# A change to a kernel

A Trainium2 kernel in raw Bass. Each change is traced through the code before it is run; then its result is given, and at the end why.

## The inputs

From the reference program:

~~~python
kernel_name = 'mk_xattn_ffn_d1_seqx_r4_a8d2b6'
~~~

The reference program's inputs, by name, type and shape:

~~~text
x: float32 [16, 256, 256]
ctx_1024: float32 [16, 77, 256]
L0_xattn_w_q: float32 [256, 256]
L0_xattn_b_q: float32 [256]
L0_xattn_w_k: float32 [256, 256]
L0_xattn_b_k: float32 [256]
L0_xattn_w_v: float32 [256, 256]
L0_xattn_b_v: float32 [256]
L0_xattn_w_o: float32 [256, 256]
L0_xattn_b_o: float32 [256]
L0_ffn_router_w: float32 [256, 8]
L0_ffn_gate_w: float32 [8, 256, 1024]
L0_ffn_up_w: float32 [8, 256, 1024]
L0_ffn_down_w: float32 [8, 1024, 256]
~~~

## The kernel

This version passes the check below. Parts that the changes do not touch are left out, as marked.

~~~python
from contextlib import ExitStack
import numpy as np
import concourse.bass as bass
from concourse import mybir
from concourse.alu_op_type import AluOpType as ALU
F32 = mybir.dt.float32
F16 = mybir.dt.float16
I32 = mybir.dt.int32
U32 = mybir.dt.uint32
ACT = mybir.ActivationFunctionType
AX = mybir.AxisListType
P = 128
B, S, D = 16, 256, 256
KS = 77
H, DK = 16, 16
E, F = 8, 1024
T = B * S
KC = D // P
NT = S // P
FC = F // P
HG = 4
UNITS = NT * H // HG
VW = DK + 1
EPS = 1e-5
WS = 32.0
S_SCALE = 1.0 / (WS * WS * 4.0)
H_DOWN = 1.0 / 256.0
TS = 256
TILE = P
LEAST = 4
PAD = LEAST * TILE
TILES = 2 * T // TILE + LEAST * E
REGION = T + PAD
RW = D + E + 1
WCOLS = 3 * KC * F
PIECE = 512
PIECES = WCOLS // PIECE
EARLY_AT = (2, 6)
FIRST_WEIGHTS = (1, 2, 0)
PIECES_AT = (0, 2, 4, 6, 8, 10, 12)
PREPARING = 3
STEPS = 2
FS = FC // STEPS
RSQRT_SEED = 0x5F3759DF
LN_STEPS = 1 + 3 + 9 + 1
LOW_ON_ACT = (0, 1, 2, 3, 4, 5, 6)
ROUTE = 3
STAGES = 6
SCATTER = 2 * NT * 16
HEADS = P // DK
SPREAD = HEADS * 16
class At:
    def __init__(self, plus, reg=None, times=0):
        self.plus, self.reg, self.times = plus, reg, times
    def __add__(self, n):
        return At(self.plus + n, self.reg, self.times)
    def __sub__(self, n):
        return self + (-n)
    def value(self, per, k=0):
        n = per * self.plus + k
        return n if self.reg is None else self.reg * (per * self.times) + n
def after(eng, sem, value):
    if not isinstance(value, int) or value > 0:
        eng.wait_ge(sem, value)
def apart(eng, passed):
    eng.sem_inc(passed, 1)
def build(nc, x, ctx_t, w_q, b_q, w_k, b_k, w_v, b_v, w_o, b_o, router_w, gate_w, up_w, down_w, out):
    rows_dram = nc.dram_tensor("expert_rows", (E * REGION, RW), F32, kind="Internal").ap()
    x_tiles = x.rearrange("(b t p) d -> b p t d", t=NT, p=P)
    out_tiles = out[0:T, :].rearrange("(b t p) d -> b p t d", t=NT, p=P)
    with ExitStack() as stack:
        def sb(name, shape, dt=F32):
            return stack.enter_context(nc.sbuf_tensor(name, shape, dt))
        def bank(name):
            return stack.enter_context(nc.psum_tensor(name, [P, 512], F32))
        def sem(name):
            return stack.enter_context(nc.semaphore(name))
        ident = sb("ident", [P, P])
        ident16 = sb("ident16", [P, P], F16)
        before = sb("before", [P, P], F16)
        ones16 = sb("ones16", [P, P], F16)
        minus16 = sb("minus16", [P, P], F16)
        expert_i = sb("expert_i", [P, E], I32)
        expert_f = sb("expert_f", [P, E])
        region_i = sb("region_i", [P, E], I32)
        token_i = sb("token_i", [P, NT], I32)
        pads = sb("pads", [P, LEAST, RW])
        w_stage = sb("w_stage", [P, 4, KC, D])
        w_hi = sb("w_hi", [P, 4, KC, D], F16)
        w_lo = sb("w_lo", [P, 4, KC, D], F16)
        r_stage = sb("r_stage", [P, KC, E])
        r_hi = sb("r_hi", [P, KC, E], F16)
        r_lo = sb("r_lo", [P, KC, E], F16)
        bq = sb("bq", [P, KC])
        bk = sb("bk", [P, KC])
        bq32 = sb("bq32", [P, KC])
        bk32 = sb("bk32", [P, KC])
        bv = sb("bv", [KS, D])
        bv32 = sb("bv32", [KS, D])
        bo = sb("bo", [1, D])
        bo_wide = sb("bo_wide", [1, D])
        bo_parts = sb("bo_parts", [DK + DK + 1, D], F16)
        row_ones = sb("row_ones", [DK + DK + 1, P], F16)
        xin = sb("xin", [P, NT, D])
        xn = sb("xn", [P, NT, D])
        ln_stats = sb("ln_stats", [P, 2 * NT, 6])
        ln_mv = sb("ln_mv", [P, 2 * NT, 2])
# ... lines 108 to 134 left out
        x2t = sb("x2t", [P, KC, 2, S], F16)
        rows = sb("rows", [P, 2, NT, RW])
        expl = sb("expl", [P, NT, E])
        top = sb("top", [P, NT, E])
# ... lines 139 to 147 left out
        slot_f = sb("slot_f", [P, NT, 2])
        slot_u = sb("slot_u", [P, 2, NT, 2], U32)
        count_f = sb("count_f", [1, E])
        tiles_f = sb("tiles_f", [1, E])
# ... lines 152 to 179 left out
        ps_xt = banks[6][:, 0:KC * TILE].bitcast(F16).rearrange("p (c l s) -> p c l s", c=KC, l=2)
        passed = sem("passed")
        w_in = [sem(f"w_in{n}") for n in range(4)]
        r_in = sem("r_in")
# ... lines 184 to 203 left out
        k_part = sem("k_part")
        v_part = sem("v_part")
        kd_ready = sem("kd_ready")
        kd_clear = sem("kd_clear")
        s_made = sem("s_made")
        max_ready = sem("max_ready")
        shifted = sem("shifted")
        exp_ready = sem("exp_ready")
        p_turned = sem("p_turned")
        pt_hi_ready = sem("pt_hi_ready")
        p_rest = sem("p_rest")
        lo_by_act = sem("lo_by_act")
        lo_by_dve = sem("lo_by_dve")
        pv_made = sem("pv_made")
        inv_ready = sem("inv_ready")
        att_ready = sem("att_ready")
        at_turned = sem("at_turned")
        at_hi_ready = sem("at_hi_ready")
        at_lo_ready = sem("at_lo_ready")
        o_made = sem("o_made")
        bo_ready = sem("bo_ready")
        x2_ready = sem("x2_ready")
        x_summed = sem("x_summed")
        x2_summed = sem("x2_summed")
        ln = sem("ln")
        x2n_ready = sem("x2n_ready")
        x2_turned = sem("x2_turned")
        x2t_ready = sem("x2t_ready")
        logits_made = sem("logits_made")
        route = sem("route")
        route_w = sem("route_w")
        route_s = sem("route_s")
        ones_set = sem("ones_set")
        token_ready = sem("token_ready")
        shift_ready = sem("shift_ready")
        expl_ready = sem("expl_ready")
        both_ready = sem("both_ready")
        ranks_made = sem("ranks_made")
        cw_ready = sem("cw_ready")
        slots_ready = sem("slots_ready")
        row_hi_ready = sem("row_hi_ready")
        row_ready = sem("row_ready")
        scattered = sem("scattered")
        x2_out = sem("x2_out")
        counted = sem("counted")
        tables_ready = sem("tables_ready")
        pad_out = sem("pad_out")
        raw_in = sem("raw_in")
        raw_free = sem("raw_free")
        xg_turned = sem("xg_turned")
        xg_ready = sem("xg_ready")
        tail_kept = sem("tail_kept")
        gu_made = sem("gu_made")
        silu_ready = sem("silu_ready")
        h_ready = sem("h_ready")
        h_hi_ready = sem("h_hi_ready")
        h_lo_ready = sem("h_lo_ready")
        y_made = sem("y_made")
        meta_ready = sem("meta_ready")
        y_ready = sem("y_ready")
        added = sem("added")
        e_scaled = sem("e_scaled")
        e_hi_ready = sem("e_hi_ready")
        e_lo_ready = sem("e_lo_ready")
        block = stack.enter_context(nc.Block())
        def load_expert(eng, e):
            for m, w in enumerate((gate_w, up_w)):
                eng.dma_start(e_stage[:, m * KC * F:(m + 1) * KC * F].rearrange("p (c f) -> p c f", c=KC),
                              w[bass.ds(e, 1), :, :].rearrange("a (c p) f -> p (a c) f", p=P)).then_inc(e_in, 16)
            eng.dma_start(e_stage[:, 2 * KC * F:].rearrange("p (c d) -> p c d", c=FC),
                          down_w[bass.ds(e, 1), :, :].rearrange("a (c p) d -> p (a c) d", p=P)).then_inc(e_in, 16)
        def spread_key(eng, par, h):
            own = slice(h * DK, (h + 1) * DK)
            eng.dma_start(k_diag[own, par, :, :, h, :], k_parts[own]).then_inc(kd_ready, 16)
        def batches(eng, body, in_between=None):
            for first in range(STAGES):
                body(*[At(first - stage) if first >= stage else None for stage in range(STAGES)])
            with eng.Fori(0, (B - STAGES) // 2) as k:
                for odd in range(2):
                    body(*[At(STAGES + odd - stage, k, 2) for stage in range(STAGES)])
            if in_between:
                in_between()
            for first in range(B, B + STAGES - 1):
                body(*[At(first - stage) if first - stage < B else None for stage in range(STAGES)])
        def early_pieces(n):
            first, end = EARLY_AT
            per = PIECES // (end - first)
            if n and n.reg is None and first <= n.plus < end:
                return range((n.plus - first) * per, (n.plus - first + 1) * per)
            return ()
        def unit(c, b, a, u):
            at, v = (c, u + UNITS) if u < 0 else (b, u) if u < UNITS else (a, u - UNITS)
            return (at, v) if at else None
        def low_done(eng, i, u):
            back, v = divmod(u, UNITS)
            on_act = v in LOW_ON_ACT
            done = [w for w in range(v + 1) if (w in LOW_ON_ACT) == on_act]
            per = len(LOW_ON_ACT) if on_act else UNITS - len(LOW_ON_ACT)
            after(eng, lo_by_act if on_act else lo_by_dve, i.value(per, per * back + len(done)))
        def of_act(u):
            return len([w for w in LOW_ON_ACT if w <= u])
        def pieces_at(j, s):
            n = j * STEPS + s
            return range(PIECES_AT[n], PIECES_AT[n + 1])
        def tile_count(eng, e):
            return eng.value_load(tiles_i[0:1, e:e + 1], min_val=LEAST, max_val=T // TILE)
        @block.sync
        def _(sp):
            weights = (w_q, w_k, w_v, w_o)
            def load_weight(n):
                sp.dma_start(w_stage[:, n, :, :], weights[n].rearrange("(c p) e -> p c e", p=P)).then_inc(w_in[n], 16)
# ... lines 315 to 325 left out
            def load_a(j):
                after(sp, xn_ready, j.value(NT))
                sp.dma_start(xin[:], x_tiles[bass.ds(j.value(1), 1)].rearrange("a p t d -> p (a t) d")).then_inc(x_in, 16)
                after(sp, cx_lo_ready, j.value(1))
                sp.dma_start(cx[:], ctx_t[bass.ds(j.value(1), 1)].rearrange("a (c p) k -> p (a c) k", p=P)).then_inc(cx_in, 16)
            def store_c(j):
                after(sp, x2_ready, j.value(1, 1))
                sp.dma_start(out_tiles[bass.ds(j.value(1), 1)].rearrange("a p t d -> p (a t) d"), x2[:]).then_inc(x2_out, 16)
            def load_c(j):
                after(sp, x2_ready, j.value(1))
                sp.dma_start(xres[:], x_tiles[bass.ds(j.value(1), 1)].rearrange("a p t d -> p (a t) d")).then_inc(xres_in, 16)
            def spread_keys(j, heads=range(HEADS)):
                after(sp, k_part, j.value(2, 2))
                apart(sp, passed)
                after(sp, s_made, j.value(UNITS, -UNITS))
                apart(sp, passed)
                for h in heads:
                    spread_key(sp, j.plus % 2, h)
            def round_of(j):
                load_a(j)
                spread_keys(j - 1)
                store_c(j - 3)
                load_c(j - 2)
            load_a(At(1))
            sp.wait_ge(kd_clear, 2)
            spread_keys(At(0), range(HEADS // 2))
            load_expert(sp, 0)
            load_a(At(2))
            spread_keys(At(1))
            round_of(At(3))
            with sp.Fori(0, (B - 4) // 2) as k:
                for odd in range(2):
                    round_of(At(4 + odd, k, 2))
            spread_keys(At(B - 1))
            for j in range(B - 3, B):
                store_c(At(j))
                if j + 1 < B:
                    load_c(At(j + 1))
            def pad_expert(e):
                at = sp.value_load(pad_i[0:1, e:e + 1], min_val=0, max_val=E * REGION - PAD)
                sp.dma_start(rows_dram[bass.ds(at, PAD), :].rearrange("(s p) w -> p s w", p=P),
                             pads[:]).then_inc(pad_out, 16)
            sp.wait_ge(tables_ready, 3)
            sp.wait_ge(const_ready, 9)
            pad_expert(0)
            sp.wait_ge(scattered, SCATTER * B)
            sp.wait_ge(pad_out, 16)
            sp.dma_start(raw[:], rows_dram[0:TILE, :]).then_inc(raw_in, 16)
            first = 0
            for e in range(E):
                n = tile_count(sp, e)
                if e + 1 < E:
                    pad_expert(e + 1)
                with sp.Fori(1, n) as j:
                    at = sp.snap(e * REGION + j * TILE)
                    sp.wait_ge(raw_free, first + j)
                    apart(sp, passed)
                    sp.dma_start(raw[:], rows_dram[bass.ds(at, TILE), :]).then_inc(raw_in, 16)
                first = sp.snap(first + n)
                if e + 1 < E:
                    sp.wait_ge(raw_free, first)
                    apart(sp, passed)
                    sp.wait_ge(pad_out, (e + 2) * 16)
                    sp.dma_start(raw[:], rows_dram[(e + 1) * REGION:(e + 1) * REGION + TILE, :]).then_inc(raw_in, 16)
            sp.wait_ge(raw_in, first * 16)
            apart(sp, passed)
            sp.wait_ge(x2_out, 16 * B)
            sp.wait_ge(added, first * 16 + 16)
            apart(sp, passed)
        @block.tensor
        def _(pe):
            def three(dst, a_hi, a_lo, b_hi, b_lo, chunks, ends=True):
                for c in range(chunks):
                    pe.matmul(dst, a_hi(c), b_hi(c), start=c == 0, stop=False)
                    pe.matmul(dst, a_hi(c), b_lo(c), start=False, stop=False)
                    mm = pe.matmul(dst, a_lo(c), b_hi(c), start=False, stop=ends and c == chunks - 1)
                return mm
            def first_use(j, sem, value):
                if j.reg is None and j.plus == 0:
                    pe.wait_ge(sem, value)
            def turn_x(j):
                after(pe, xn_ready, j.value(NT, NT))
                after(pe, kv_full, j.value(KC + 1, KC + 1))
                for t in range(NT):
                    for c in range(KC):
                        mm = pe.transpose(ps_a[:, c * S + t * P:c * S + (t + 1) * P], xn[:, t, c * P:(c + 1) * P], ident[:])
                mm.then_inc(xt_turned, 1)
            def project_kv(j):
# ... lines 414 to 430 left out
            def score(i, par, u):
                t, v = divmod(u, UNITS // NT)
                m, half = divmod(v, 2)
                if u == 0:
                    after(pe, q_lo_ready, i.value(KC, KC))
# ... lines 436 to 441 left out
            def turn_probs(i, u):
                after(pe, exp_ready, i.value(UNITS, u + 1))
                low_done(pe, i, u - 2)
                for h in range(HG):
                    mm = pe.matmul(ps_probs[u % 2][0:KS, h * P:(h + 1) * P], probs[:, u % 2, h, :], ident[:], is_transpose=True,
                                   start=h == 0, stop=h == HG - 1)
                mm.then_inc(p_turned, 1)
            def take_high(i, u):
                after(pe, pt_hi_ready, i.value(UNITS, u + 1))
                pe.matmul(ps_probs[u % 2][0:KS, :], minus16[0:KS, 0:KS], pt_hi[:, u % 2, :],
                          start=False, stop=True, skip_group_check=True).then_inc(p_rest, 1)
            def weigh_values(i, par, u):
                t, v = divmod(u, UNITS // NT)
                if u == 0:
                    after(pe, v_part, i.value(2, 2))
# ... lines 457 to 465 left out
            def turn_att(j):
                after(pe, att_ready, j.value(NT, NT))
                after(pe, x2_ready, j.value(1))
                for t in range(NT):
                    for c in range(KC):
                        mm = pe.transpose(ps_c[:, c * S + t * P:c * S + (t + 1) * P], att[:, t, c * P:(c + 1) * P], ident[:])
                mm.then_inc(at_turned, 1)
# ... lines 473 to 482 left out
            def turn_x2(r, par):
                after(pe, row_ready, r.value(2, 2))
                after(pe, slots_ready, r.value(1))
                parts = rows[:, par, :, 0:D].bitcast(F16)
                for c in range(KC):
                    for l in range(2):
                        for t in range(NT):
                            mm = pe.transpose(ps_x2t[:, c, l, t * P:(t + 1) * P],
                                              parts[:, t, l * D + c * P:l * D + (c + 1) * P], ident16[:])
                mm.then_inc(x2_turned, 1)
# ... lines 493 to 500 left out
            def ranks(r):
                after(pe, both_ready, r.value(1, 1))
                pe.matmul(ps_ranks[0], before[:], both16[:, 0, :], start=True, stop=True)
                pe.matmul(ps_ranks[1], before[:], both16[:, 1, :], start=True, stop=False)
                pe.matmul(ps_ranks[1], ones16[:], both16[:, 0, :], start=False, stop=True)
                pe.matmul(ps_ranks[2], ones16[:], both16[:, 0, :], start=True, stop=False)
                pe.matmul(ps_ranks[2], ones16[:], both16[:, 1, :], start=False, stop=True).then_inc(ranks_made, 1)
            pe.wait_ge(const_ready, 9)
            def body(n, a, b, c, r, z):
                extra = {0: [(z, ranks)],
                         1: [(a, turn_x), (c, turn_att)],
                         2: [(a, project_q)],
                         3: [(c, project_o)],
                         4: [(r, lambda r: turn_x2(r, r.plus % 2))],
                         5: [(r, router)],
                         7: [(n, project_kv)]}
                for u in range(UNITS):
                    if at := unit(c, b, a, u + 2):
                        score(at[0], at[0].plus % 2, at[1])
                    if (at := unit(c, b, a, u - 1)) and at[1] in LOW_ON_ACT:
                        take_high(*at)
                    if at := unit(c, b, a, u - 2):
                        weigh_values(at[0], at[0].plus % 2, at[1])
                    if b:
                        turn_probs(b, u)
                    for at, stage in extra.get(u, []):
                        if at:
                            stage(at)
            batches(pe, body)
            def turn_rows(g):
                pe.wait_ge(raw_in, g * 16 + 16)
                parts = raw[:, 0:D].bitcast(F16)
                for c in range(KC):
                    for l in range(2):
                        mm = pe.transpose(ps_xt[:, c, l, :], parts[:, l * D + c * P:l * D + (c + 1) * P], ident16[:])
                mm.then_inc(xg_turned, 1)
# ... lines 537 to 583 left out
        def _(act):
            def split_weight(n):
                act.wait_ge(w_in[n], 16)
                act.activation(w_hi[:, n, :, :], w_stage[:, n, :, :], ACT.Copy, scale=WS).then_inc(w_hi_ready, 1)
            def split_later():
                split_weight(3)
                act.wait_ge(r_in, 80)
                act.activation(r_hi[:], r_stage[:], ACT.Copy, scale=WS).then_inc(w_hi_ready, 1)
                act.wait_ge(bias_ready, 6)
            def spread_half():
                act.wait_ge(kd_clear, 2)
                act.wait_ge(k_part, 2)
                for h in range(HEADS // 2, HEADS):
                    spread_key(act, 0, h)
            for n in FIRST_WEIGHTS:
                split_weight(n)
            def split_x(j):
                after(act, xt_turned, j.value(1, 1))
                after(act, q_made, j.value(1))
                act.activation(xt_hi[:].rearrange("p c s -> p (c s)"), ps_a[:], ACT.Copy).then_inc(xt_hi_ready, 1)
            def split_q(j, par):
                after(act, q_made, j.value(1, 1))
                after(act, s_made, j.value(UNITS, -UNITS))
                for m in range(KC):
                    act.activation(q_hi[:, par, m, :], ps_a[:, m * S:(m + 1) * S], ACT.Identity,
                                   bias=bq32[:, m:m + 1]).then_inc(q_hi_ready, 1)
            def exponentials(i, u):
                after(act, shifted, i.value(UNITS, u + 1))
                act.activation(probs[:, u % 2, :, :], probs[:, u % 2, :, :], ACT.Exp, scale=S_SCALE).then_inc(exp_ready, 1)
            def split_probs(i, u):
                after(act, p_turned, i.value(UNITS, u + 1))
                after(act, pv_made, i.value(UNITS, u - 1))
                act.activation(pt_hi[:, u % 2, :], ps_probs[u % 2][0:KS, :], ACT.Copy).then_inc(pt_hi_ready, 1)
            def split_att(j):
                after(act, at_turned, j.value(1, 1))
                after(act, o_made, j.value(1))
                act.activation(at_hi[:].rearrange("p c s -> p (c s)"), ps_c[:], ACT.Copy).then_inc(at_hi_ready, 1)
            def copy_x2(r):
                after(act, x2_turned, r.value(1, 1))
                act.activation(x2t[:].rearrange("p c l s -> p (c l s)"), ps_x2t[:].rearrange("p c l s -> p (c l s)"),
                               ACT.Copy).then_inc(x2t_ready, 1)
            def split_weights(e, parity, n):
                cols = slice(n * PIECE, (n + 1) * PIECE)
                act.activation(e_hi[:, parity, cols], e_stage[:, cols], ACT.Copy, scale=WS).then_inc(e_hi_ready, 1)
            def router_exp(r):
                after(act, shift_ready, r.value(1, 1))
                act.activation(expl[:], expl[:], ACT.Exp, scale=1.0 / WS).then_inc(expl_ready, 1)
            def low_probs(i, u):
                after(act, p_rest, i.value(len(LOW_ON_ACT), of_act(u)))
                act.activation(pt_lo[:, u % 2, :], ps_probs[u % 2][0:KS, :], ACT.Copy).then_inc(lo_by_act, 1)
            def norm(j, which, src, dst, used, per, ready, m):
                after(act, ln, m.value(LN_STEPS, LN_STEPS))
                after(act, used, j.value(per))
                for t in range(NT):
                    at = which * NT + t
                    act.activation(dst[:, t, :], src[:, t, :], ACT.Identity, bias=ln_bias[:, at:at + 1],
                                   scale=ln_rstd[:, at:at + 1]).then_inc(ready, 1)
            def body(n, a, b, c, r, z):
                m = a or (r and r + 3)
                first = a and a.reg is None and a.plus == 0
                second = a and a.reg is None and a.plus == 1
                extra = {0: [(a and not second, lambda _: norm(a, 0, xin, xn, xt_turned, 1, xn_ready, m)),
                             (first, lambda _: split_later())],
                         1: [(a, split_x), (c, split_att), (first, lambda _: spread_half())],
                         2: [(r, lambda j: norm(j, 1, x2, x2n, row_ready, 2, x2n_ready, m))],
                         3: [(a, lambda j: split_q(j, j.plus % 2)),
                             (first, lambda _: norm(n, 0, xin, xn, xt_turned, 1, xn_ready, n))],
                         4: [(r, copy_x2)],
                         7: [(r, router_exp)]}
                for u in range(UNITS):
                    if (at := unit(c, b, a, u - 1)) and at[1] in LOW_ON_ACT:
                        low_probs(*at)
                    if at := unit(c, b, a, u + 1):
                        exponentials(*at)
                    if b:
                        split_probs(b, u)
                    for at, stage in extra.get(u, []):
                        if at:
                            stage(at)
            def load_next():
                act.wait_ge(e_lo_ready, PIECES)
                load_expert(act, 1)
            batches(act, body, load_next)
            def silu_step(g, s):
                act.wait_ge(gu_made, g * STEPS + (s + 1))
                act.activation(g_act[:, s, :], ps_gate[s][:], ACT.Silu, scale=1.0 / WS).then_inc(silu_ready, 1)
                act.wait_ge(h_ready, g * STEPS + (s + 1))
                act.activation(h_hi[:, s * FS:(s + 1) * FS, :].rearrange("p f t -> p (f t)"), h_full[:, s, :],
                               ACT.Copy).then_inc(h_hi_ready, 1)
# ... lines 673 to 693 left out
        def _(dve):
            def twos(ap):
                return ap.unsqueeze(2)
            def low_weight(k, n):
                dve.wait_ge(w_hi_ready, k)
                dve.scalar_tensor_tensor(w_lo[:, n, :, :].rearrange("p c e -> p (c e)"),
                                         w_stage[:, n, :, :].rearrange("p c e -> p (c e)"), WS,
                                         w_hi[:, n, :, :].rearrange("p c e -> p (c e)"), ALU.mult, ALU.subtract).then_inc(w_lo_ready, 1)
            def prepare():
                dve.memset(ln_mv[:], 0.0).then_inc(bias_ready, 1)
                dve.memset(bo_parts[:], 0.0).then_inc(bo_ready, 1)
                dve.memset(row_ones[:], WS).then_inc(bo_ready, 1)
                dve.wait_ge(bias_ready, 1)
            def prepare_first():
# ... lines 708 to 713 left out
                for full, scaled in ((bq, bq32), (bk, bk32), (bv, bv32)):
                    dve.tensor_scalar(scaled[:], full[:], WS, None, ALU.mult).then_inc(bias_ready, 1)
                dve.tensor_scalar(bo_wide[:], bo[:], WS, None, ALU.mult).then_inc(bo_ready, 1)
                dve.wait_ge(bias_ready, 6)
            def prepare_later():
# ... lines 719 to 725 left out
            def sum_x(j, which, src, come, per, ready):
                after(dve, come, j.value(per, per))
                for t in range(NT):
                    ins = dve.bn_stats(ln_stats[:, which * NT + t, :], src[:, t, :])
                ins.then_inc(ready, 1)
            def statistics(m, n, c):
                cols = slice(0 if n else NT, 2 * NT if c else NT)
                var, tmp, rstd, bias, mv = ln_var[:, cols], ln_tmp[:, cols], ln_rstd[:, cols], ln_bias[:, cols], ln_mv[:, cols, :]
                done = 0
                def step(ins):
                    nonlocal done
                    ins.then_inc(ln, 1)
                    done += 1
                def settle():
                    after(dve, ln, m.value(LN_STEPS, done))
                if n:
                    after(dve, x_summed, n.value(1, 1))
                if c:
                    after(dve, x2_summed, c.value(1, 1))
                apart(dve, passed)
                for at in range(2 * NT)[cols]:
                    ins = dve.bn_aggr(ln_mv[:, at, :], ln_stats[:, at, :])
                step(ins)
                yield
                settle()
                step(dve.tensor_scalar(var, mv[:, :, 1], EPS, None, ALU.add))
                yield
                settle()
                step(dve.tensor_scalar(tmp.bitcast(I32), var.bitcast(I32), 1, None, ALU.logical_shift_right))
                yield
                settle()
                if n:
                    after(dve, xn_ready, n.value(NT))
                if c:
                    after(dve, x2n_ready, c.value(NT))
                step(dve.tensor_scalar(rstd.bitcast(I32), tmp.bitcast(I32), -1.0, float(RSQRT_SEED), ALU.mult, ALU.add))
                for _ in range(3):
                    yield
                    settle()
                    step(dve.tensor_tensor(tmp, rstd, rstd, ALU.mult))
                    yield
                    settle()
                    step(dve.scalar_tensor_tensor(tmp, tmp, -0.5, var, ALU.mult, ALU.mult))
                    yield
                    settle()
                    step(dve.scalar_tensor_tensor(rstd, tmp, 1.5, rstd, ALU.add, ALU.mult))
                yield
                settle()
                step(dve.scalar_tensor_tensor(bias, mv[:, :, 0], -1.0, rstd, ALU.mult, ALU.mult))
                assert done == LN_STEPS
            def low_x(j):
                after(dve, xt_hi_ready, j.value(1, 1))
                dve.tensor_tensor(xt_lo[:].rearrange("p c s -> p (c s)"), ps_a[:], xt_hi[:].rearrange("p c s -> p (c s)"),
                                  ALU.subtract).then_inc(xt_lo_ready, 1)
            def full_kv(j):
                after(dve, kv_made, j.value(1, 1))
                after(dve, k_part, j.value(2))
                after(dve, v_part, j.value(2))
                for m in range(KC):
                    dve.tensor_scalar(k_full[:, m, :], ps_a[:, m * KS:(m + 1) * KS], bk32[:, m:m + 1], None,
                                      ALU.add).then_inc(kv_full, 1)
                dve.tensor_tensor(v_full[:], ps_a[0:KS, KC * KS:KC * KS + D], bv32[:], ALU.add).then_inc(kv_full, 1)
            def high_rows(r, par):
                after(dve, x2n_ready, r.value(NT, NT))
                after(dve, scattered, r.value(SCATTER, -SCATTER))
                dve.tensor_copy(rows[:, par, :, 0:D].bitcast(F16)[:, :, 0:D], x2n[:]).then_inc(row_hi_ready, 1)
            def low_q(j, par):
                after(dve, q_hi_ready, j.value(KC, KC))
                for m in range(KC):
                    dve.scalar_tensor_tensor(q_lo[:, par, m, :], ps_a[:, m * S:(m + 1) * S], bq32[:, m:m + 1],
                                             q_hi[:, par, m, :], ALU.add, ALU.subtract).then_inc(q_lo_ready, 1)
            def scores(u):
                return ps_score[u % 2][:, 0:HG * KS].rearrange("p (h k) -> p h k", h=HG)
            def maximum(i, u):
                after(dve, s_made, i.value(UNITS, u + 1))
                dve.tensor_reduce(row_max[:, u % 2, :], scores(u), AX.X, ALU.max).then_inc(max_ready, 1)
            def shift(i, u):
                after(dve, max_ready, i.value(UNITS, u + 1))
                after(dve, p_turned, i.value(UNITS, u - 1))
                dve.tensor_tensor(probs[:, u % 2, :, :], scores(u), twos(row_max[:, u % 2, :]).broadcast_to([P, HG, KS]),
                                  ALU.subtract).then_inc(shifted, 1)
            def low_probs(i, u):
                after(dve, pt_hi_ready, i.value(UNITS, u + 1))
                dve.tensor_tensor(pt_lo[:, u % 2, :], ps_probs[u % 2][0:KS, :], pt_hi[:, u % 2, :],
                                  ALU.subtract).then_inc(lo_by_dve, 1)
            def normalize(i, t):
                heads = ps_att[:, 0:H * VW].rearrange("p (h w) -> p h w", h=H)
                after(dve, pv_made, i.value(UNITS, (t + 1) * UNITS // NT))
                dve.reciprocal(inv_sum[:], heads[:, :, DK]).then_inc(inv_ready, 1)
                after(dve, inv_ready, i.value(NT, t + 1))
                after(dve, at_turned, i.value(1))
                dve.tensor_tensor(att[:, t, :].rearrange("p (h w) -> p h w", h=H), heads[:, :, 0:DK],
                                  twos(inv_sum[:]).broadcast_to([P, H, DK]), ALU.mult).then_inc(att_ready, 1)
            def low_att(j):
                after(dve, at_hi_ready, j.value(1, 1))
                dve.tensor_tensor(at_lo[:].rearrange("p c s -> p (c s)"), ps_c[:], at_hi[:].rearrange("p c s -> p (c s)"),
                                  ALU.subtract).then_inc(at_lo_ready, 1)
            def residual(j):
                after(dve, o_made, j.value(1, 1))
                after(dve, xres_in, j.value(16, 16))
                after(dve, x2_out, j.value(16))
                after(dve, x2n_ready, j.value(NT))
                dve.scalar_tensor_tensor(x2[:].rearrange("p t d -> p (t d)"), ps_c[:], 1.0 / (WS * WS),
                                         xres[:].rearrange("p t d -> p (t d)"), ALU.mult, ALU.add).then_inc(x2_ready, 1)
            def wide(ap):
                return ap.unsqueeze(2).broadcast_to([P, NT, E])
            def route_top(r):
                done = 0
                def step(ins):
                    nonlocal done
                    ins.then_inc(route, 1)
                    done += 1
                def settle():
                    after(dve, route, r.value(ROUTE, done))
                after(dve, logits_made, r.value(1, 1))
                apart(dve, passed)
                for t in range(NT):
                    ins = dve.max(top[:, t, :], ps_logits[:, t, :])
                step(ins)
                yield
                settle()
                dve.tensor_tensor(expl[:], ps_logits, wide(top[:, :, 0]), ALU.subtract).then_inc(shift_ready, 1)
                apart(dve, passed)
                for t in range(NT):
                    ins = dve.max_index(top_at[:, t, :], top[:, t, :], ps_logits[:, t, :])
                step(ins)
                yield
                settle()
                step(dve.tensor_tensor(pick[:], expert_f[:].unsqueeze(1).unsqueeze(2).broadcast_to([P, NT, 2, E]),
                                       top_at[:, :, 0:2].unsqueeze(3).broadcast_to([P, NT, 2, E]), ALU.is_equal))
                yield
                settle()
                dve.tensor_tensor(both16[:], pick[:, :, 0, :], pick[:, :, 1, :], ALU.add).then_inc(both_ready, 1)
            def combine_weights(r, par):
                after(dve, expl_ready, r.value(1, 1))
                done = 0
                def step(ins):
                    nonlocal done
                    ins.then_inc(route_w, 1)
                    done += 1
# ... lines 866 to 874 left out
                after(dve, route_w, r.value(3, done))
                after(dve, row_ready, r.value(2, 2))
                dve.tensor_tensor(rows[:, par, :, D:D + E], weight[:], expl[:], ALU.mult).then_inc(cw_ready, 1)
            def take_slots(r, par):
                after(dve, ranks_made, r.value(1, 1))
                done = 0
                def step(ins):
                    nonlocal done
                    ins.then_inc(route_s, 1)
                    done += 1
                def settle():
                    after(dve, route_s, r.value(4, done))
# ... lines 887 to 889 left out
                step(dve.tensor_tensor(next_row[:], ps_ranks[NT], next_row[:], ALU.add))
                yield
                settle()
                step(dve.tensor_tensor(slot_of[:], pick[:], slot[:].unsqueeze(2).broadcast_to([P, NT, 2, E]), ALU.mult))
                yield
                settle()
                step(dve.tensor_reduce(slot_f[:], slot_of[:], AX.X, ALU.add))
                yield
                settle()
                dve.tensor_copy(slot_u[:, par, :, :], slot_f[:]).then_inc(slots_ready, 1)
            def low_weights(e, parity, n):
                cols = slice(n * PIECE, (n + 1) * PIECE)
                dve.wait_ge(e_hi_ready, e * PIECES + (n + 1))
                dve.scalar_tensor_tensor(e_lo[:, parity, cols], e_stage[:, cols], WS, e_hi[:, parity, cols],
                                         ALU.mult, ALU.subtract).then_inc(e_lo_ready, 1)
            def body(n, a, b, c, r, z):
                m = n or (c and c + 3)
                under_way = []
                def between():
                    for chain in under_way:
                        next(chain, None)
                def finish(chain):
                    for _ in chain:
                        pass
                def start(chain):
                    under_way.append(chain)
                if n and not b:
                    filling(n, a)
                    return
                weights_chain = combine_weights(z, z.plus % 2) if z else None
                slots_chain = take_slots(z, z.plus % 2) if z else None
                inner = {2: [(a, low_x)],
                         3: [(n, lambda j: sum_x(j, 0, xin, x_in, 16, x_summed)),
                             (r, lambda j: high_rows(j, j.plus % 2))],
                         4: [(c, residual)]}
                outer = {0: [(a, full_kv)],
                         1: [(c, lambda j: normalize(j, 1))],
                         2: [(c, low_att)],
                         4: [(c, lambda j: sum_x(j, 1, x2, x2_ready, 1, x2_summed)), (a, lambda j: low_q(j, j.plus % 2)),
                             (m, lambda j: start(statistics(j, n, c)))],
                         5: [(b, lambda j: normalize(j, 0))],
                         6: [(z, lambda j: finish(weights_chain)), (z, lambda j: finish(slots_chain))]}
                starts = {1: [(z, lambda j: start(weights_chain))],
                          2: [(z, lambda j: start(slots_chain))],
                          7: [(r, lambda j: start(route_top(j)))]}
                for u in range(UNITS):
                    for at, stage in starts.get(u, []):
                        if at:
                            stage(at)
                    following = unit(c, b, a, u + 1)
                    if following:
                        maximum(*following)
                        between()
                    if (at := unit(c, b, a, u - 1)) and at[1] not in LOW_ON_ACT:
                        low_probs(*at)
                        between()
                    for at, stage in inner.get(u, []):
                        if at:
                            stage(at)
                            between()
                    if following:
                        shift(*following)
                        between()
                    for at, stage in outer.get(u, []):
                        if at:
                            stage(at)
                            between()
                while under_way:
                    under_way = [chain for chain in under_way if next(chain, False) is None]
            def filling(n, a):
                if not a:
                    prepare()
                    sum_x(n, 0, xin, x_in, 16, x_summed)
                    for _ in statistics(n, n, None):
                        pass
                    prepare_first()
                    return
                full_kv(a)
                prepare_later()
                low_x(a)
                sum_x(n, 0, xin, x_in, 16, x_summed)
                for _ in statistics(n, n, None):
                    pass
                low_q(a, a.plus % 2)
                maximum(a, 0)
                shift(a, 0)
            batches(dve, body)
            dve.wait_ge(slots_ready, B)
            done = 0
            def step(ins):
                nonlocal done
                ins.then_inc(counted, 1)
                done += 1
                dve.wait_ge(counted, done)
# ... lines 984 to 988 left out
            dve.tensor_copy(pad_i[:], next_row[0:1, :]).then_inc(tables_ready, 1)
            dve.tensor_scalar(rest_i[:], tiles_f[:, E - 1:E], -1.0, None, ALU.add).then_inc(tables_ready, 1)
            def take_rows(g):
                dve.wait_ge(xg_turned, g + 1)
                after(dve, gu_made, g * STEPS)
                dve.tensor_copy(xg[:], ps_xt).then_inc(xg_ready, 1)
                after(dve, tail_kept, g)
                dve.tensor_copy(tail_in[:], raw[:, D:RW]).then_inc(raw_free, 1)
            def keep_tail(g):
                dve.wait_ge(raw_free, g + 1)
                after(dve, meta_ready, g * 2)
                dve.tensor_copy(tail[:], tail_in[:]).then_inc(tail_kept, 1)
            def finish(g, e):
                dve.wait_ge(added, g * 16)
                dve.wait_ge(tail_kept, g)
                dve.tensor_copy(tok_row[:], tail[:, E:E + 1].bitcast(U32)).then_inc(meta_ready, 1)
                dve.tensor_copy(w_row[:], tail[:, e:e + 1]).then_inc(meta_ready, 1)
                dve.wait_ge(meta_ready, g * 2)
                dve.wait_ge(y_made, g)
                dve.tensor_scalar(y_sb[:], ps_y[:, 0:D], w_row[:], 8.0 / WS, ALU.mult, ALU.mult).then_inc(y_ready, 1)
            def combine(g, s):
                dve.wait_ge(silu_ready, g * STEPS + (s + 1))
                dve.scalar_tensor_tensor(h_full[:, s, :], ps_up[s][:], H_DOWN, g_act[:, s, :],
                                         ALU.mult, ALU.mult).then_inc(h_ready, 1)
            def low_h(g, s):
                dve.wait_ge(h_hi_ready, g * STEPS + (s + 1))
                dve.tensor_tensor(h_lo[:, s * FS:(s + 1) * FS, :].rearrange("p f t -> p (f t)"), h_full[:, s, :],
                                  h_hi[:, s * FS:(s + 1) * FS, :].rearrange("p f t -> p (f t)"), ALU.subtract).then_inc(h_lo_ready, 1)
            def tile(g, e, e_before, goes_on, pieces=((), ())):
                combine(g, 0)
                if e_before is not None:
                    finish(g, e_before)
                low_h(g, 0)
# ... lines 1022 to 1033 left out
            for e in range(E):
                n = tile_count(dve, e)
                prepare = PREPARING if e + 1 < E else 1
                for j in range(prepare):
                    before_it = e if j else e - 1 if e else None
                    tile(first + j if e == 0 else dve.snap(first + j), e, before_it, True,
                         [pieces_at(j, s) for s in range(STEPS)] if e + 1 < E else ((), ()))
# ... lines 1041 to 1048 left out
        def _(pool):
# ... lines 1050 to 1065 left out
            pool.iota(region_i[:], pattern=[[REGION, E]], base=0, channel_multiplier=0).then_inc(const_ready, 1)
            pool.iota(token_i[:], pattern=[[P, NT]], base=0, channel_multiplier=1).then_inc(const_ready, 1)
            pool.iota(pads[:, :, RW - 1].bitcast(I32), pattern=[[0, LEAST]], base=T, channel_multiplier=1).then_inc(const_ready, 1)
            for par in range(2):
                pool.memset(v_parts[:, par, 0, :, DK:VW], 1.0).then_inc(ones_set, 1)
                pool.memset(v_parts[:, par, 1, :, DK:VW], 0.0).then_inc(ones_set, 1)
            def clear_keys():
                for par in range(2):
                    pool.memset(k_diag[:, par].rearrange("p l c h k -> p (l c h k)"), 0.0).then_inc(kd_clear, 1)
                pool.wait_ge(const_ready, 9)
                pool.wait_ge(ones_set, 4)
                pool.dma_start(out[T:T + TS, :].rearrange("(s p) d -> p s d", p=P), pads[:, 0:TS // P, 0:D]).then_inc(added, 16)
            def split_expert(pieces):
                pool.wait_ge(e_in, 48)
                for n in pieces:
                    cols = slice(n * PIECE, (n + 1) * PIECE)
                    pool.tensor_scalar(e_stage[:, cols], e_stage[:, cols], WS, None, ALU.mult).then_inc(e_scaled, 1)
                    pool.wait_ge(e_scaled, n + 1)
                    pool.tensor_copy(e_hi[:, 0, cols], e_stage[:, cols]).then_inc(e_hi_ready, 1)
                    pool.wait_ge(e_hi_ready, n + 1)
                    pool.tensor_tensor(e_lo[:, 0, cols], e_stage[:, cols], e_hi[:, 0, cols], ALU.subtract).then_inc(e_lo_ready, 1)
            def split_cx(j):
                after(pool, cx_in, j.value(16, 16))
                after(pool, kv_made, j.value(1))
                apart(pool, passed)
                pool.tensor_copy(cx_hi[:], cx[:]).then_inc(cx_hi_ready, 1)
                after(pool, cx_hi_ready, j.value(1, 1))
                pool.tensor_tensor(cx_lo[:], cx[:], cx_hi[:], ALU.subtract).then_inc(cx_lo_ready, 1)
            def split_kv(j, par):
                after(pool, kv_full, j.value(KC + 1, KC + 1))
                after(pool, kd_ready, j.value(SPREAD))
                apart(pool, passed)
                pool.tensor_copy(k_parts[:, 0, :, :], k_full[:]).then_inc(k_part, 1)
                after(pool, k_part, j.value(2, 1))
                pool.tensor_tensor(k_parts[:, 1, :, :], k_full[:], k_parts[:, 0, :, :], ALU.subtract).then_inc(k_part, 1)
                after(pool, pv_made, j.value(UNITS, -UNITS))
                v_heads = v_full[:].rearrange("k (h w) -> k h w", h=H)
                apart(pool, passed)
                pool.tensor_copy(v_parts[:, par, 0, :, 0:DK], v_heads).then_inc(v_part, 1)
                after(pool, v_part, j.value(2, 1))
                pool.tensor_tensor(v_parts[:, par, 1, :, 0:DK], v_heads, v_parts[:, par, 0, :, 0:DK], ALU.subtract).then_inc(v_part, 1)
            def make_rows(j, par):
                after(pool, scattered, j.value(SCATTER, -SCATTER))
                parts = rows[:, par, :, 0:D].bitcast(F16)
                apart(pool, passed)
                pool.tensor_copy(rows[:, par, :, RW - 1].bitcast(I32), token_i[:]).then_inc(row_ready, 1)
                after(pool, row_hi_ready, j.value(1, 1))
                after(pool, row_ready, j.value(2, 1))
                pool.tensor_tensor(parts[:, :, D:2 * D], x2n[:], parts[:, :, 0:D], ALU.subtract).then_inc(row_ready, 1)
                pool.tensor_scalar(token_i[:], token_i[:], float(S), None, ALU.add).then_inc(token_ready, 1)
                after(pool, token_ready, j.value(1, 1))
            def scatter(r, par):
                after(pool, row_ready, r.value(2, 2))
                after(pool, cw_ready, r.value(1, 1))
                after(pool, slots_ready, r.value(1, 1))
                apart(pool, passed)
                for t in range(NT):
                    for k in range(2):
                        pool.indirect_dma_start(rows_dram, bass.IndirectOffsetOnAxis(slot_u[:, par, t, k:k + 1], 0),
                                                rows[:, par, t, :], None).then_inc(scattered, 16)
            def body(n, a, b, c, r, z):
                if a:
                    split_kv(a, a.plus % 2)
                if r:
                    make_rows(r, r.plus % 2)
                if n:
                    split_cx(n)
                if not a:
                    if n:
                        clear_keys()
                if z:
                    scatter(z, z.plus % 2)
                if pieces := early_pieces(n):
                    split_expert(pieces)
            batches(pool, body)
            pool.wait_ge(x2_out, 16 * B)
            pool.wait_ge(tables_ready, 3)
            total = 0
            for e in range(E):
                total = pool.snap(total + tile_count(pool, e))
            with pool.Fori(0, total) as g:
                pool.wait_ge(added, g * 16 + 16)
                pool.wait_ge(y_ready, g + 1)
                apart(pool, passed)
                pool.indirect_dma_start(out, bass.IndirectOffsetOnAxis(tok_row[:], 0),
                                        y_sb[:], None, compute_op=ALU.add).then_inc(added, 16)
def kernel(**inputs):
    import concourse.bacc as bacc
    from concourse.bass_utils import run_bass_kernel_spmd
    g = {n: np.asarray(a) for n, a in inputs.items()}
    turned = lambda a: np.ascontiguousarray(np.swapaxes(a, -1, -2))
    columns = lambda a: a.reshape(KC, P).T
    arrays = {
        "x": np.ascontiguousarray(g["x"].reshape(T, D)),
        "ctx_t": turned(g["ctx_1024"]),
        "w_q": turned(g["L0_xattn_w_q"]), "b_q": columns(g["L0_xattn_b_q"]),
        "w_k": turned(g["L0_xattn_w_k"]), "b_k": columns(g["L0_xattn_b_k"]),
        "w_v": turned(g["L0_xattn_w_v"]), "b_v": g["L0_xattn_b_v"],
        "w_o": turned(g["L0_xattn_w_o"]), "b_o": g["L0_xattn_b_o"],
        "router_w": g["L0_ffn_router_w"], "gate_w": g["L0_ffn_gate_w"],
        "up_w": g["L0_ffn_up_w"], "down_w": g["L0_ffn_down_w"],
    }
    nc = bacc.Bacc("TRN2", target_bir_lowering=False, num_devices=1)
    arrays = {f"in_{n}": np.ascontiguousarray(a) for n, a in arrays.items()}
    args = [nc.dram_tensor(n, a.shape, mybir.dt.from_np(a.dtype), kind="ExternalInput").ap() for n, a in arrays.items()]
    args.append(nc.dram_tensor("out_0", (T + TS, D), F32, kind="ExternalOutput").ap())
    build(nc, *args)
    result = run_bass_kernel_spmd(nc, [arrays], core_ids=[0])
    return result.results[0]["out_0"][0:T].reshape(B, S, D)
~~~

## The check

Each version is built for the chip and then run in the instruction-level simulator with its race detector on. The run must end, and the outputs must be finite and agree with the reference within bounds. A version can fail by a data race, a semaphore race, a deadlock, NaN or inf, wrong values, a read of memory that it has not written, or a refusal by the build. The simulator fills memory that was never written with NaN and refuses most reads of bytes that still belong to an earlier tile.

## Change 1, to the kernel above

~~~diff
--- before.py
+++ after.py
@@ -62,6 +62,8 @@
 def after(eng, sem, value):
     if not isinstance(value, int) or value > 0:
         eng.wait_ge(sem, value)
+def same_parity(j):
+    return At(j.plus // 2, j.reg, j.times // 2)
 def apart(eng, passed):
     eng.sem_inc(passed, 1)
 def build(nc, x, ctx_t, w_q, b_q, w_k, b_k, w_v, b_v, w_o, b_o, router_w, gate_w, up_w, down_w, out):
@@ -243,7 +245,7 @@
         slots_ready = sem("slots_ready")
         row_hi_ready = sem("row_hi_ready")
         row_ready = sem("row_ready")
-        scattered = sem("scattered")
+        scattered = [sem("scattered_even"), sem("scattered_odd")]
         x2_out = sem("x2_out")
         counted = sem("counted")
         tables_ready = sem("tables_ready")
@@ -368,7 +370,8 @@
             sp.wait_ge(tables_ready, 3)
             sp.wait_ge(const_ready, 9)
             pad_expert(0)
-            sp.wait_ge(scattered, SCATTER * B)
+            for par in range(2):
+                sp.wait_ge(scattered[par], SCATTER * B // 2)
             sp.wait_ge(pad_out, 16)
             sp.dma_start(raw[:], rows_dram[0:TILE, :]).then_inc(raw_in, 16)
             first = 0
@@ -787,7 +790,7 @@
                 dve.tensor_tensor(v_full[:], ps_a[0:KS, KC * KS:KC * KS + D], bv32[:], ALU.add).then_inc(kv_full, 1)
             def high_rows(r, par):
                 after(dve, x2n_ready, r.value(NT, NT))
-                after(dve, scattered, r.value(SCATTER, -SCATTER))
+                after(dve, scattered[par], same_parity(r).value(SCATTER))
                 dve.tensor_copy(rows[:, par, :, 0:D].bitcast(F16)[:, :, 0:D], x2n[:]).then_inc(row_hi_ready, 1)
             def low_q(j, par):
                 after(dve, q_hi_ready, j.value(KC, KC))
@@ -929,8 +932,7 @@
                              (m, lambda j: start(statistics(j, n, c)))],
                          5: [(b, lambda j: normalize(j, 0))],
                          6: [(z, lambda j: finish(weights_chain)), (z, lambda j: finish(slots_chain))]}
-                starts = {1: [(z, lambda j: start(weights_chain))],
-                          2: [(z, lambda j: start(slots_chain))],
+                starts = {1: [(z, lambda j: start(weights_chain)), (z, lambda j: start(slots_chain))],
                           7: [(r, lambda j: start(route_top(j)))]}
                 for u in range(UNITS):
                     for at, stage in starts.get(u, []):
@@ -1105,7 +1107,7 @@
                 after(pool, v_part, j.value(2, 1))
                 pool.tensor_tensor(v_parts[:, par, 1, :, 0:DK], v_heads, v_parts[:, par, 0, :, 0:DK], ALU.subtract).then_inc(v_part, 1)
             def make_rows(j, par):
-                after(pool, scattered, j.value(SCATTER, -SCATTER))
+                after(pool, scattered[par], same_parity(j).value(SCATTER))
                 parts = rows[:, par, :, 0:D].bitcast(F16)
                 apart(pool, passed)
                 pool.tensor_copy(rows[:, par, :, RW - 1].bitcast(I32), token_i[:]).then_inc(row_ready, 1)
@@ -1114,27 +1116,38 @@
                 pool.tensor_tensor(parts[:, :, D:2 * D], x2n[:], parts[:, :, 0:D], ALU.subtract).then_inc(row_ready, 1)
                 pool.tensor_scalar(token_i[:], token_i[:], float(S), None, ALU.add).then_inc(token_ready, 1)
                 after(pool, token_ready, j.value(1, 1))
-            def scatter(r, par):
-                after(pool, row_ready, r.value(2, 2))
-                after(pool, cw_ready, r.value(1, 1))
-                after(pool, slots_ready, r.value(1, 1))
+            def scatter(r, par, first, end):
+                if first == 0:
+                    after(pool, row_ready, r.value(2, 2))
+                    after(pool, cw_ready, r.value(1, 1))
+                    after(pool, slots_ready, r.value(1, 1))
                 apart(pool, passed)
-                for t in range(NT):
-                    for k in range(2):
-                        pool.indirect_dma_start(rows_dram, bass.IndirectOffsetOnAxis(slot_u[:, par, t, k:k + 1], 0),
-                                                rows[:, par, t, :], None).then_inc(scattered, 16)
+                for s in range(first, end):
+                    t, k = divmod(s, 2)
+                    pool.indirect_dma_start(rows_dram, bass.IndirectOffsetOnAxis(slot_u[:, par, t, k:k + 1], 0),
+                                            rows[:, par, t, :], None).then_inc(scattered[par], 16)
+            def landed(r, par, count):
+                pool.wait_ge(scattered[par], same_parity(r).value(SCATTER, 16 * count))
+                apart(pool, passed)
             def body(n, a, b, c, r, z):
                 if a:
                     split_kv(a, a.plus % 2)
+                if z and n:
+                    scatter(z, z.plus % 2, 0, 1)
                 if r:
                     make_rows(r, r.plus % 2)
+                if z and n:
+                    scatter(z, z.plus % 2, 1, 2)
                 if n:
                     split_cx(n)
                 if not a:
                     if n:
                         clear_keys()
-                if z:
-                    scatter(z, z.plus % 2)
+                if z and n:
+                    landed(z, z.plus % 2, 2)
+                    scatter(z, z.plus % 2, 2, 4)
+                if z and not n:
+                    scatter(z, z.plus % 2, 0, 2 * NT)
                 if pieces := early_pieces(n):
                     split_expert(pieces)
             batches(pool, body)
~~~

### Trace

1. Hunks in diff order.
 - `same_parity(j)` is added: `At(j.plus // 2, j.reg, j.times // 2)`.
 - `scattered` becomes a list of two semaphores, one more than before.
 - SP's final wait becomes two waits of `SCATTER * B // 2`.
 - `high_rows` (DVE) and `make_rows` (Pool) wait on `scattered[par]`; both write `rows[:, par]`.
 - DVE's `starts` moves `slots_chain` from u=2 to u=1.
 - `scatter` takes `first, end`, has its three waits only for `first == 0`, and increments `scattered[par]`.
 - `landed` is added: a wait for `16 * count` of this batch's scatters.
 - Pool's `body`: with `z and n`, scatter 0 comes before `make_rows(r)`, scatter 1 before `split_cx(n)`, and scatters 2 and 3 after `landed(z, ., 2)`. With no n, all four stay at the old place.

2. Arithmetic. SCATTER = 2*2*16 = 64. `high_rows(r)` must wait for batches r-2, r-4, ..., which number r//2. r=0,1 give 0 (skipped by `after`), and r=2,3 give 64. In the loop r is `At(2 + odd, k, 2)`. `same_parity` makes it plus 1, times 1, so the value is 64k+64. For r=2+2k and r=3+2k, r//2 = k+1, equal. z is `At(1 + odd, k, 2)`. For odd=0, z=1+2k has par 1 and base 64k; for odd=1, z=2+2k has par 0 and base 64(k+1). Both agree with z//2. At the tail r=15 gives 7*64=448. SP's 64*16//2=512 is eight batches times 64 on each semaphore, so no wait is unreachable or short.

3. Can a partial count let `landed` pass early? The Trainium skill's DMA page warns that two DMAs sharing a semaphore can fill each other's counts, and that only the full amount means that data landed. When scatter 0 of z is issued, batch z-2 has landed in full, because `make_rows(z)` one body earlier waited for `scattered[par] >= 64*(z//2)`. Only scatters 0 and 1 of z are then in flight on that semaphore, 16 each, and the wait is base+32, their full sum. For z=0 it is 32; for z=1 at k=0 it is 32; for z=2 it is 96. Scatters 2 and 3 follow the wait. No other increment can meet it.

4. Can DVE's or Pool's wait at 64*(r//2) be met by the wrong scatters? Later increments of that parity come from `scatter(r)`, which needs `slots_ready` and `cw_ready` of r, and row_ready 2r+2, hence `row_hi_ready` after DVE's wait. Batch z=r-1 counts on the other semaphore, which the new order needs, since scatter 0 of z now precedes `make_rows(r)`. The separation closes this.

5. Are rows overwritten while a scatter reads them? Scatters of z read `rows[:, z par]`; `make_rows(r)` and `high_rows(r)` write the other half, with r=z+1. That half was last read by scatters of z-1=r-2, covered by step 4's waits. `combine_weights(z)` writes columns D:D+E after `row_ready` 2z+2, itself after `make_rows(z)` waited for z-2. `slot_u[:, par]` is written by `take_slots(z)`, and its readers, the scatters of z-2, were waited for by DVE's `high_rows(z)` one body earlier. Each buffer keeps its two-batch distance.

6. DRAM: formerly `make_rows(z+1)` held every scatter of z until z-1 had landed. Now scatter 0 of z may run beside scatters 2 and 3 of z-1. Do they share rows of `rows_dram`? Slots come from ranks plus `next_row`, which advances by each batch's totals (`ps_ranks[NT] + next_row`), so two batches take different rows. The lines that form `slot` are left out, but they are not changed. Nothing reads `rows_dram` until SP has seen 512 and 512. Scatters 1 to 3 are issued after `make_rows(r)` has waited for z-1. The count in flight in the steady state stays at or below four; the last drained bodies are as before.

7. Deadlock: PE at u=4 runs `turn_x2(r)`, needing `row_ready` 2r+2 from `make_rows(r)`, which now sits behind scatter 0 of z, needing `cw_ready` and `slots_ready` z+1. Can DVE finish both chains while PE is held at u=4? PE has by then issued score 6 (s_made 7 within the batch) and turned unit 4. DVE's maximum(u+1) at u=5 needs seven, so DVE can pass u=1 to 4 entirely. `between()` calls: three at u=1, four at u=2, four at u=3, six at u=4, in a full body. `route_s` counts four steps and `route_w` three per batch, plus each final operation. Some yields are in lines left out, but the printed increments show short chains, well under seventeen turns. The old code already held `turn_x2` for `slots_ready` z+1, so the genuinely new dependence is `cw_ready`.

8. Do the chains or the DVE stages before them wait on `make_rows(r)`? `combine_weights` needs `expl_ready` z+1 (ACT u=7 of the previous body) and row_ready of z. `high_rows(r)` needs x2n of r, whose ACT `norm` needs only row_ready 2r, batch z. `residual(c)` needs `o_made`, from PE u=3, plus loads and stores of earlier rounds. `sum_x(n)` needs `x_in`; SP issues that before waiting for this round's `cx_lo_ready`. None goes through this body's `make_rows` or `split_cx`, so no cycle forms.

9. The earlier `slots_chain`: its first turn, at DVE u=1, waits for `ranks_made` z+1. PE issues `ranks(z)` at u=0 after `turn_probs(b, 0)`, whose exponentials come from the previous body, and after `both_ready`, set when the previous DVE body drained. PE u=0 needs nothing from DVE u=1. The read of `ps_ranks` follows the matmuls, and `turn_x2` still waits for `slots_ready` before its own write. `pick` and `expl` are rewritten by `route_top(r)` at u=7, after the u=6 finishes. The two chains now interleave from their first steps; each settles on its own semaphore (`route_w`, `route_s`). The printed operands share only reads; middle lines of `combine_weights` and `take_slots` are left out.

10. Edges. At first=5, z=0 and n=5, so scatter 0 follows `split_kv(4)`, its waits are 2, 1 and 1, and early pieces come last. In drained bodies n is None: `make_rows(r)` then all four scatters, with `first == 0` keeping the waits. Each batch issues exactly four scatters. Scatters 1 to 3 without waits of their own follow scatter 0's on the same Pool sequence, and the waits block that sequencer. `slot_u` and rows do not change meanwhile.

11. Build: `value` in `landed` has the same form, register times constant plus constant, as other waits. No new operand shape or buffer appears; every use of `scattered` in the printed code is indexed.

12. Weighing: the riskiest new access is scatter 0 of z issued before `make_rows(r)`, in flight beside z-1's scatters and ahead of PE's u=4 dependence. The parity wait `same_parity(j).value(SCATTER)` closes the buffer side, and DVE's progress through u=4 closes the cycle. The remaining doubt is scratch shared by the two chains in unseen lines. The forecast is that the version passes.

Verdict before the run: it passes the check (chance of passing: 89 in 100).

### Result

The version passed the check. It also gave the right result on a Trainium2 chip.

## Why change 1 passed

A near version failed with a semaphore race:

~~~text
SemaphoreRace: Pool (I-10074) waits for semaphore $168 scattered >= 32, which can be met by Pool (I-10053) (incremented it to 16), Pool (I-10063) (incremented it to 32) and also by Pool (I-10063) (incremented it to 32), Pool (I-10072) (incremented it to 48): on hardware the wait may pass after either.
~~~

From that version to this one (the hunks that bear on the fault; one other is left out):

~~~diff
--- before.py
+++ after.py
@@ -63,4 +63,6 @@
     if not isinstance(value, int) or value > 0:
         eng.wait_ge(sem, value)
+def same_parity(j):
+    return At(j.plus // 2, j.reg, j.times // 2)
 def apart(eng, passed):
     eng.sem_inc(passed, 1)
@@ -244,5 +246,5 @@
         row_hi_ready = sem("row_hi_ready")
         row_ready = sem("row_ready")
-        scattered = sem("scattered")
+        scattered = [sem("scattered_even"), sem("scattered_odd")]
         x2_out = sem("x2_out")
         counted = sem("counted")
@@ -788,5 +791,5 @@
             def high_rows(r, par):
                 after(dve, x2n_ready, r.value(NT, NT))
-                after(dve, scattered, r.value(SCATTER, -SCATTER))
+                after(dve, scattered[par], same_parity(r).value(SCATTER))
                 dve.tensor_copy(rows[:, par, :, 0:D].bitcast(F16)[:, :, 0:D], x2n[:]).then_inc(row_hi_ready, 1)
             def low_q(j, par):
@@ -1105,5 +1108,5 @@
                 pool.tensor_tensor(v_parts[:, par, 1, :, 0:DK], v_heads, v_parts[:, par, 0, :, 0:DK], ALU.subtract).then_inc(v_part, 1)
             def make_rows(j, par):
-                after(pool, scattered, j.value(SCATTER, -SCATTER))
+                after(pool, scattered[par], same_parity(j).value(SCATTER))
                 parts = rows[:, par, :, 0:D].bitcast(F16)
                 apart(pool, passed)
@@ -1119,11 +1122,11 @@
                     after(pool, cw_ready, r.value(1, 1))
                     after(pool, slots_ready, r.value(1, 1))
-                    apart(pool, passed)
+                apart(pool, passed)
                 for s in range(first, end):
                     t, k = divmod(s, 2)
                     pool.indirect_dma_start(rows_dram, bass.IndirectOffsetOnAxis(slot_u[:, par, t, k:k + 1], 0),
-                                            rows[:, par, t, :], None).then_inc(scattered, 16)
-            def landed(r, count):
-                pool.wait_ge(scattered, r.value(SCATTER, 16 * count))
+                                            rows[:, par, t, :], None).then_inc(scattered[par], 16)
+            def landed(r, par, count):
+                pool.wait_ge(scattered[par], same_parity(r).value(SCATTER, 16 * count))
                 apart(pool, passed)
             def body(n, a, b, c, r, z):
@@ -1142,7 +1145,6 @@
                         clear_keys()
                 if z and n:
-                    scatter(z, z.plus % 2, 2, 3)
-                    landed(z, 2)
-                    scatter(z, z.plus % 2, 3, 4)
+                    landed(z, z.plus % 2, 2)
+                    scatter(z, z.plus % 2, 2, 4)
                 if z and not n:
                     scatter(z, z.plus % 2, 0, 2 * NT)
~~~

The fragile place is `landed`, a wait on part of a batch's scatters. This version calls `landed(z, z.plus % 2, 2)` before `scatter(z, z.plus % 2, 2, 4)`. `make_rows(z)` one body earlier waited for every previous scatter of that parity. So only scatters 0 and 1 can raise the semaphore from its base, and base + 32 is their full sum.

The near version issued `scatter(z, z.plus % 2, 2, 3)` before `landed(z, 2)`. Its message shows the result: for `scattered >= 32` the simulator names I-10053 with I-10063, or I-10063 with I-10072. Three DMAs shared a count meant for two. The rule is in the message and in the Trainium skill's DMA page: DMAs in flight on one semaphore can fill each other's counts.

The parity split guards a second place. Scatter 0 of z now precedes `make_rows(r)`, with r = z+1. On one semaphore, the wait for 64·z would share its count with that scatter. `scattered[par]` puts it on the other semaphore, and `same_parity(r).value(SCATTER)` counts only r-2 and its like. The message does not name that pair. No run of a version with the new `landed` order and one semaphore is shown.

The trace in hindsight. The forecast was right. Step 3 decided it: only scatters 0 and 1 are in flight at a wait for base + 32. Step 4 supplied the parity split. Recounted were the 32, 32 and 96 of step 3, 448 and 512 in step 2, and three, four, four and six `between()` calls in step 7, seventeen in all. One statement is too strong: step 8 says that ACT's `norm` for r needs only `row_ready` 2r, but `norm` also waits for `ln`, whose count `statistics` completed in the previous DVE body. Step 8 also leaves out that `residual(c)` waits for `x2n_ready` of r. Neither wait needs this body's `make_rows`, so its conclusion stands. Steps 6, 7 and 9 leaned on left-out lines of `take_slots` and `combine_weights`. The result settles for this run the doubts on chain length and shared scratch, and the chip run gave right values.

To carry over. When scatters are split around a wait on a partial count, list every DMA that can be in flight on that semaphore at each wait, and check that the value waited for counts all of them that are ordered neither after the wait nor after the increments that it counts, including a scatter moved ahead of an older wait.
